# A change to a kernel

A Trainium2 kernel in raw Bass. Each change is traced through the code before it is run; then its result is given, and at the end why.

## The inputs

From the reference program:

~~~python
kernel_name = 'mk_perceiver_d2_seqx_r8_5d47d2'
~~~

The reference program's inputs, by name, type and shape:

~~~text
x: float32 [2, 128, 256]
ctx_2048: float32 [2, 2048, 256]
itok_BxS_0_1023: int32 [2, 128]
L0_xattn_W_kvc: float32 [256, 64]
L0_xattn_W_dq: float32 [256, 96]
L0_xattn_W_uq: float32 [96, 2048]
L0_xattn_W_qr: float32 [96, 1024]
L0_xattn_W_uk: float32 [64, 2048]
L0_xattn_W_kr: float32 [64, 64]
L0_xattn_W_uv: float32 [64, 2048]
L0_xattn_W_o: float32 [2048, 256]
L0_attn_W_in: float32 [1024, 256]
L0_attn_conv_w: float32 [512, 4]
L0_attn_conv_b: float32 [512]
L0_attn_W_x: float32 [160, 512]
L0_attn_W_dt: float32 [512, 128]
L0_attn_b_dt: float32 [512]
L0_attn_A_log: float32 [512, 16]
L0_attn_Dp: float32 [512]
L0_attn_W_out: float32 [256, 512]
L0_ffn_W1: float32 [1024, 256]
L0_ffn_W2: float32 [256, 1024]
L1_xattn_Wq: float32 [256, 256]
L1_xattn_bq: float32 [256]
L1_xattn_Wkv: float32 [256, 512]
L1_xattn_bkv: float32 [512]
L1_xattn_Wp: float32 [256, 256]
L1_xattn_bp: float32 [256]
L1_attn_weight_qkv: float32 [768, 256]
L1_attn_weight_out: float32 [256, 256]
L1_ffn_router_weight: float32 [8, 256]
L1_ffn_sh_gate: float32 [1024, 256]
L1_ffn_sh_up: float32 [1024, 256]
L1_ffn_sh_down: float32 [256, 1024]
L1_ffn_r_gate: float32 [128, 256]
L1_ffn_r_up: float32 [128, 256]
L1_ffn_r_down: float32 [256, 128]
~~~

## The kernel

This version passes the check below. Parts that the changes do not touch are left out, as marked.

~~~python
from contextlib import ExitStack
import concourse.bass as bass
from concourse import mybir
ALU = mybir.AluOpType
ACT = mybir.ActivationFunctionType
AX = mybir.AxisListType
F32 = mybir.dt.float32
BF16 = mybir.dt.bfloat16
F16 = mybir.dt.float16
U8 = mybir.dt.uint8
I32 = mybir.dt.int32
P = 128
B, L, D = 2, 128, 256
T = B * L
CH = D // P
NKEY = 2048
KEYS = B * NKEY
# ... lines 18 to 20 left out
H = 16
HD, KVC, QC, R = 128, 64, 96, 64
LOOKBACK = 8
WIN = LOOKBACK + 1
GQ = P // H
NG = T // GQ
GB = NG // B
GK = GQ * WIN
GK1 = GK + 1
MLA_SCALE = float((HD + R) ** -0.5)
# ... lines 31 to 35 left out
HW = D // H
PAIRS = H // 2
PR = 2 * 3 * HW
CK = 512
CT = CK // P
NC = KEYS // CK
KT = KEYS // P
QMAX = 127.0
# ... lines 44 to 50 stand in the diff
W3 = 2 * (CH * D + D) + CH * 3 * D + CH * D + 2 * CH * (FF + P) + (FT + 1) * D + CH * E
ARENA = 40400
KV_LINKS = 3
# ... lines 54 to 59 stand in the diff
    def __call__(self, ins):
# ... lines 61 to 67 stand in the diff
        def sem(name):
            return ctx.enter_context(nc.semaphore(name))
        def dram(name, shape, dt):
            return nc.dram_tensor(name, shape, dt).ap()
        ps = ctx.enter_context(nc.psum_tensor("ps", [P, 8, 512], F32))
        cst = sb("cst", [P, CST])
        ident, qcos, qsin = cst[:, 0:128], cst[:, 128:256], cst[:, 256:384]
        ones, negdiag, jidx = cst[:, 384:512], cst[:, 512:520], cst[:, 520:529]
# ... lines 76 to 84 left out
        w1 = sb("w1", [P, W1])
        vrow = sb("vrow", [P, PAIRS, KT * 2 * HW], F16)
        arena = sb("arena", [P, ARENA])
        at = [0]
        def phase(start=0):
            at[0] = start
        def take(shape, dt=F32, rows=P):
            n = 1
            for s in shape:
                n *= s
            words = n if dt in (F32, I32) else (n + 1) // 2 if dt in (BF16, F16) else n // 4
            a = arena[0:rows, at[0]:at[0] + words]
            at[0] += words
            assert at[0] <= ARENA, (at[0], ARENA)
            if dt != F32:
                a = a.bitcast(dt)
            if len(shape) > 1:
                names = "abcd"[:len(shape)]
# ... lines 103 to 120 stand in the diff
        w_o = take([H, D])
        w_vo = take([PAIRS, D])
        g_at = at[0]
        grow = take([B, WIN * D])
        r_at = at[0]
        rrow = take([B, WIN * 2 * R])
        gT_at = at[0]
        gT = take([CH, WIN, P])
        krow = take([B, WIN, 2 * KVC])
        kcat = take([B, WIN, P])
        qT = take([NG, H, GQ])
        q_cT = take([T])
        rq = take([2, 2, 2, T])
        rk = take([2, 2, 3, R])
# ... lines 135 to 142 left out
        kid = take([NG, WIN])
        ge = take([NG, WIN])
# ... lines 145 to 148 left out
        mT = take([B * CH])
        phase(g_at)
        pT = take([NG, P])
        phase(r_at)
# ... lines 153 to 162 stand in the diff
            taken[0] += n
            return w1[:, taken[0] - n:taken[0]]
        w_in = part(CH * 2 * DI).rearrange("p (c n) -> p c n", c=CH)
# ... lines 166 to 173 left out
        assert taken[0] == W1
        phase()
# ... lines 176 to 181 left out
        bcT = take([T], rows=2 * DS)
# ... lines 183 to 190 left out
        w2_at = at[0]
        w2 = take([W2])
        cx = take([CT, D])
        cT = take([CH, CK])
        kmx = take([CT * H])
        ksc = take([CT * H])
        krs = take([CT * H])
        vq_at = at[0]
        kb = take([CT, D])
        tq = take([CT * H, HW])
        kq = take([CT * H, HW])
        r1 = take([CT * H, HW])
        k3 = take([CT, H, 3, HW], BF16)
        ktc = take([PAIRS, CK], BF16, rows=PR)
# ... lines 205 to 208 left out
        phase(vq_at)
        vqb = take([CH, KEYS], BF16)
        w_f1 = w2[:, 0:CH * FF].rearrange("p (c n) -> p c n", c=CH)
        w_f2 = w2[:, CH * FF:CH * FF + FT * D].rearrange("p (c n) -> p c n", c=FT)
        phase()
        hq = take([FT, T])
        aT = take([FT, T])
        assert at[0] <= w2_at
        phase()
        kqs = take([2, KEYS + 2 * T], BF16, rows=PR)
# ... lines 219 to 223 left out
        oall = take([PAIRS, 4, HW])
        zall = take([PAIRS, 4])
# ... lines 226 to 231 left out
        tail_at = at[0]
        qz = take([PAIRS, 2, T], BF16, rows=PR)
        sqa = take([PAIRS, 8])
        hmask = take([2], rows=PR)
# ... lines 236 to 240 left out
        phase(tail_at)
        onrm = take([B, D])
        rz = take([PAIRS * 4])
# ... lines 244 to 261 left out
        w3_at = max(at[0], tail_at + 3100)
        phase(w3_at)
# ... lines 264 to 267 left out
        w3a = at[0] - w3_at
# ... lines 269 to 271 left out
        w_su = take([CH, FF + P])
        w_sd = take([FT + 1, D])
        w_rt = take([CH, E])
# ... lines 275 to 294 stand in the diff
        mla_done = sem("mla_done")
        ld_w2 = sem("ld_w2")
        cx_tr = sem("cx_tr")
# ... lines 298 to 314 left out
        st_out = sem("st_out")
        half = sem("half")
        ln_var = sem("ln_var")
# ... lines 318 to 324 stand in the diff
        krs_ready = sem("krs_ready")
        tq_ready = sem("tq_ready")
        k_int = sem("k_int")
# ... lines 328 to 331 left out
        mx_ready = sem("mx_ready")
        mx_scaled = sem("mx_scaled")
        nb_ready = sem("nb_ready")
# ... lines 335 to 353 stand in the diff
        xz_sb = sem("xz_sb")
        aneg_ready = sem("aneg_ready")
        conv = sem("conv")
# ... lines 357 to 385 left out
        te_ready = sem("te_ready")
        moe_gu = sem("moe_gu")
        moe_h = sem("moe_h")
# ... lines 389 to 400 stand in the diff
        xc_ready = sem("xc_ready")
        skip = sem("skip")
        kb_sb = sem("kb_sb")
# ... lines 404 to 416 left out
        kt_scr = dram("kt_scr", (PR, PAIRS, KEYS), BF16)
        kv_scr = dram("kv_scr", (T, WIN, KVC), F32)
        bc_scr = dram("bc_scr", (DS, 2, T), F32)
        def bank(k, at_, n, row=0, rows=P):
            return ps[row:row + rows, k, at_:at_ + n]
        block = ctx.enter_context(nc.Block())
        @block.sync
        def _(sp):
            sp.dma_start(seg_i[:, :], seg_d).then_inc(ld_seg, 16)
            sp.dma_start(xres[:, :, :], x_d).then_inc(ld_x, 16)
# ... lines 427 to 448 stand in the diff
            sp.dma_start(bc_scr.rearrange("s a t -> a s t"), bcT[0:2 * DS, :]).then_inc(st_bc, 16)
            sp.wait_ge(st_bc, 16)
            sp.wait_ge(mla_done, 1)
            sp.dma_start(w2[:, :], w2_d).then_inc(ld_w2, 16)
            with sp.Fori(0, NC) as i:
                key0, states = sp.snap(i * CK), [sp.snap(2 * i + s) for s in range(2)]
                sp.wait_ge(cx_tr, i + 1)
                sp.dma_start(cx[:, :, :], ctx_d[bass.ds(key0, CK), :].rearrange("(p t) d -> p t d", t=CT)).then_inc(ld_cx, 16)
# ... lines 457 to 465 left out
            sp.wait_ge(kt_stored, 16 * NC + 16)
            sp.dma_start(w3[:, 0:w3a], w3_d[:, 0:w3a]).then_inc(ld_w3a, 16)
            sp.dma_start(w3[:, w3a:W3], w3_d[:, w3a:W3]).then_inc(ld_w3b, 16)
# ... lines 469 to 474 left out
            def pair_values(it, kk, n):
                sp.dma_start(sqs[:, kk, :], sqa[:, bass.ds(n, 1), :].rearrange("q o n -> q (o n)")).then_inc(ld_sqs[kk], 16)
                sp.dma_start(vss[:, kk, :], vrow[:, bass.ds(n, 1), :].rearrange("k o n -> k (o n)")).then_inc(ld_vss[kk], 16)
# ... lines 478 to 488 left out
            sp.dma_start(out_d, xres[:, :, :]).then_inc(st_out, 16)
            sp.wait_ge(st_out, 16)
        @block.gpsimd
        def _(pool):
            pool.memset(neghalf[:, :], -0.5).then_inc(half, 1)
            pool.wait_ge(half, 1)
# ... lines 495 to 499 left out
            for b in range(B):
                pool.indirect_dma_start(grow[:, b, :], None, ctx_d, bass.IndirectOffsetOnAxis(ap=idx[:, b:b + 1], axis=0))\
                    .then_inc(got_rows[b], 16)
# ... lines 503 to 508 stand in the diff
                pool.wait_ge(ld_b[s], 16 * i + 16)
                pool.wait_ge(h_ready, 2 * i + s + 1)
                pool.tensor_tensor(dbx[:, s], u[:, :, :], bc[:, s, 0, :].unsqueeze(1).broadcast_to([P, ET, T]), ALU.mult)\
# ... lines 512 to 514 left out
            wide = [P, CT * H, HW]
            def scaled(i):
                pool.wait_ge(krs_ready, i + 1)
                pool.tensor_tensor(tq[:, :, :], kb.rearrange("p t (h d) -> p (t h) d", h=H),
                                   krs.unsqueeze(2).broadcast_to(wide), ALU.mult).then_inc(tq_ready, 1)
            def quantised(i):
                pool.wait_ge(k_int, i + 1)
                pool.tensor_tensor(kq[:, :, :], tq[:, :, :], ksc.unsqueeze(2).broadcast_to(wide), ALU.mult).then_inc(kq_ready, 1)
# ... lines 523 to 525 left out
            with pool.Fori(0, NC - 1) as i:
# ... lines 527 to 530 left out
            quantised(NC - 1)
            root(2)
            root(3)
            pool.wait_ge(pe_step, FF_OUT)
            pool.memset(hmask[0:PR, :], 1.0).then_inc(hmask_set, 1)
            pool.wait_ge(hmask_set, 1)
            pool.affine_select(out=hmask[0:PR, 0:1], in_=hmask[0:PR, 0:1], compare_op=ALU.is_ge, fill=0.0, base=PR // 2 - 1,
                               pattern=[[0, 1]], channel_multiplier=-1).then_inc(hmask_set, 1)
            pool.affine_select(out=hmask[0:PR, 1:2], in_=hmask[0:PR, 1:2], compare_op=ALU.is_ge, fill=0.0, base=-(PR // 2),
# ... lines 540 to 560 left out
        def _(act):
            link = Chain(act, act_chain)
            def columns(k):
                act.wait_ge(ln_tr, k + 1)
# ... lines 565 to 570 stand in the diff
                               bank(n, 0, 512, 0, QC).rearrange("p (h k) -> p h k", h=8), ACT.Copy).then_inc(wabs_sb, 1)
# ... lines 572 to 599 stand in the diff
                    act.activation(krow[:, b, 3 * f:3 * f + 3, 0:KVC],
                                   bank(6 + n % 2, 0, 3 * P).rearrange("p (j k) -> p j k", j=3)[:, :, 0:KVC], ACT.Copy)\
                       .then_inc(kc_sb, 1)
            for n in range(6):
# ... lines 604 to 619 stand in the diff
                               .rearrange("p (g r) -> p g r", g=4), ACT.Copy).then_inc(pt_sb, 1)
            columns(1)
            for m in range(4):
                act.wait_ge(xz, m + 1)
                if m < 2:
                    act.activation(xpad[:, 2 * m:2 * m + 2, :, DC - 1:LP], bank(m, 0, 512)
                                   .rearrange("p (t b l) -> p t b l", t=2, b=B), ACT.Copy).then_inc(xz_sb, 1)
                else:
                    act.activation(zT[:, (m - 2) * 512:(m - 1) * 512], bank(m, 0, 512), ACT.Copy).then_inc(xz_sb, 1)
            act.wait_ge(ld_w1, 16)
            link(act.activation(aneg[:, :, :], a_log, ACT.Exp))
            act.activation(aneg[:, :, :], aneg[:, :, :], ACT.Copy, scale=-1.0).then_inc(aneg_ready, 1)
            act.wait_ge(conv, 1)
            act.activation(th[:, :], acc.rearrange("p t n -> p (t n)"), ACT.Tanh, scale=0.5).then_inc(xc_tanh, 1)
            act.wait_ge(pe_step, DBC)
            act.activation(dtT[:, :], bank(4, 0, T), ACT.Copy).then_inc(dt_sb, 1)
            act.activation(bcT[0:2 * DS, :], bank(4, T, T, 0, 2 * DS), ACT.Copy).then_inc(dt_sb, 1)
            act.wait_ge(dlin_ps, 1)
            link(act.activation(th[:, :], acc.rearrange("p t n -> p (t n)"), ACT.Abs))
            link(act.activation(th[:, :], th[:, :], ACT.Exp, scale=-1.0))
# ... lines 640 to 642 left out
            def decay(i, s):
                act.wait_ge(h_ready, 2 * i + s + 1)
                for t in range(ET):
                    ins = act.activation(dA[:, s, t, :].rearrange("p (b l) -> p b l", b=B)[:, :, 1:L],
                                         delta[:, t, :].rearrange("p (b l) -> p b l", b=B)[:, :, 1:L], ACT.Exp,
                                         scale=aneg[:, t, bass.ds(2 * i + s, 1)])
# ... lines 649 to 652 left out
            def context_columns(i):
                act.wait_ge(cx_tr, i + 2)
                act.wait_ge(v_ps, 2 * i + 2)
                for c in range(CH):
                    act.activation(cT[:, c, :], bank(c, 0, CK), ACT.Copy).then_inc(cT_sb, 1)
# ... lines 658 to 662 left out
            def first_part(i):
                act.wait_ge(kq_ready, i + 2)
                act.wait_ge(ktc_tr, 4 * i + 1)
                act.activation(k3.rearrange("k t h a d -> k (t h) a d")[:, :, 0, :], kq[:, :, :], ACT.Copy).then_inc(k_hi, 1)
            def second_part(i):
                act.wait_ge(r1_ready, i + 1)
                act.activation(k3.rearrange("k t h a d -> k (t h) a d")[:, :, 1, :], r1[:, :, :], ACT.Copy).then_inc(k_hi, 1)
            def key_columns(i):
                for n in (0, 2):
# ... lines 672 to 674 left out
                    act.activation(ktc[:, 2 * n:2 * n + 2, :].rearrange("p a k -> p (a k)"),
                                   bank(4 + n % 2, 0, 512, 0, PR).bitcast(BF16), ACT.Copy).then_inc(ktc_sb[0], 1)
# ... lines 677 to 684 left out
            with act.Fori(0, NC - 1) as i:
# ... lines 686 to 693 left out
            first_part(NC - 1)
            second_part(NC - 1)
            key_columns(NC - 1)
            keys_out(NC - 1)
            act.wait_ge(vsc_ready, 1)
            for m in range(CH):
                act.activation(vT[:, m, :], vT[:, m, :], ACT.Identity, bias=cst[:, 529:530], scale=vrs[:, m:m + 1]).then_inc(v_round, 1)
            act.activation(th[:, :], zT[:, :], ACT.Tanh, scale=0.5).then_inc(z_tanh, 1)
# ... lines 702 to 713 left out
            def probabilities(it, j, half):
# ... lines 715 to 723 left out
                act.activation(out8[:, :, :, :, 0], s_sb[:, j % 2, keys].rearrange("q (n a w) -> q n a w", a=2, w=P), ACT.Exp,
                               bias=nb[:, j % 2:j % 2 + 1], scale=sqs[:, kk, j % 4:j % 4 + 1],
                               accum_out=zs[:, kk, half, j % 4:j % 4 + 1]).then_inc(p_ready, 1)
# ... lines 727 to 740 left out
            for half in range(2):
                probabilities(0, 0, half)
# ... lines 743 to 748 left out
            act.wait_ge(pe_step, ON_TR)
            for c in range(CH):
                act.activation(onT[:, c, :], bank(4, c * T, T), ACT.Copy, scale=vsc[:, c:c + 1]).then_inc(on_cols, 1)
            columns(4)
            act.wait_ge(pe_step, QKV)
            act.activation(q1[:, :], bank(2, 0, D), ACT.Copy, scale=HW ** -0.5).then_inc(q1_sb, 1)
            act.activation(orow[:, 0, :], bank(0, D, D), ACT.Copy).then_inc(oa_rows, 1)
# ... lines 756 to 758 left out
            act.activation(oaT.rearrange("p c t -> p (c t)"), bank(3, 0, 512), ACT.Copy).then_inc(oa_cols, 1)
# ... lines 760 to 762 left out
            for m in range(FT + 1):
# ... lines 764 to 766 left out
                act.activation(tg[:, m % 2, :], bank(m % 4, 0, T), ACT.Tanh, scale=0.5).then_inc(moe_t, 1)
        @block.vector
        def _(dve):
# ... lines 770 to 788 left out
            link(dve.tensor_scalar(base[:, :], segf[:, :], float(-LOOKBACK), float(NKEY - WIN), ALU.add, ALU.min))
            link(dve.tensor_scalar(base[:, :], base[:, :], 0.0, None, ALU.max))
            dve.tensor_copy(idx[:, B:2 * B], base[:, :])
            for b in range(B):
                ins = dve.tensor_scalar(idx[:, b:b + 1], base[:, b:b + 1], float(b * NKEY), None, ALU.add)
# ... lines 794 to 798 left out
            link(dve.tensor_scalar(baseg[:, :], low[:, :], float(NKEY - WIN), 0.0, ALU.min, ALU.max))
            wide = [P, NG, WIN]
            link(dve.tensor_tensor(kid, baseg.unsqueeze(2).broadcast_to(wide), jidx.unsqueeze(1).broadcast_to(wide), ALU.add))
            link(dve.tensor_tensor(ge, kid, low.unsqueeze(2).broadcast_to(wide), ALU.is_ge))
            link(dve.tensor_tensor(kid, kid, segh.unsqueeze(2).broadcast_to(wide), ALU.is_le))
# ... lines 804 to 807 left out
            full = [P, NG, WIN, GQ]
            link(dve.tensor_tensor(mask[:, :, 0:GK].rearrange("p g (j i) -> p g j i", j=WIN),
                                   ge.unsqueeze(3).broadcast_to(full),
                                   negdiag.unsqueeze(1).unsqueeze(1).broadcast_to(full), ALU.add))
            dve.tensor_copy(sc[:, :, GK:GK1], mask[:, :, GK:GK1])
            for p in range(PAIRS):
                dve.wait_ge(qpair, p + 1)
                four = [R, 2, B, L]
                cosb = qcos[R:2 * R, :].unsqueeze(1).unsqueeze(1).broadcast_to(four)
                sinb = qsin[R:2 * R, :].unsqueeze(1).unsqueeze(1).broadcast_to(four)
                r = rq[R:2 * R, p % 2]
                if p >= 2:
                    dve.wait_ge(qr_sb, p - 1)
# ... lines 821 to 830 stand in the diff
                    dve.wait_ge(got_rope[b], 16)
                dve.wait_ge(kc_sb, n + 1)
                if n >= 2:
                    dve.wait_ge(kr_sb, n - 1)
                r = rk[:, n % 2]
                raw = bank(6 + n % 2, 0, 3 * P).rearrange("p (j k) -> p j k", j=3)[:, :, KVC:2 * KVC]
                cs_ = rrow[:, b, :].rearrange("p (j k) -> p j k", j=WIN)[:, 3 * f:3 * f + 3, :]
                dve.tensor_tensor(r[:, 0], raw, cs_[:, :, 0:R], ALU.mult)
                dve.tensor_tensor(r[:, 1, :, 0:R // 2], raw[:, :, R // 2:R], cs_[:, :, R:R + R // 2], ALU.mult)
                ins = dve.tensor_tensor(r[:, 1, :, R // 2:R], raw[:, :, 0:R // 2], cs_[:, :, R + R // 2:2 * R], ALU.mult)
                ins.then_inc(kr_ps, 1)
                dve.wait_ge(kr_ps, n + 1)
                dve.tensor_tensor(krow[:, b, 3 * f:3 * f + 3, KVC:2 * KVC], r[:, 0], r[:, 1], ALU.add).then_inc(kr_sb, 1)
            for n in range(8):
# ... lines 845 to 847 left out
                if n % 4 == 3:
                    b = n // 4
                    s = sc[:, b * GB:(b + 1) * GB, :]
                    dve.wait_ge(sc_ps, n + 1)
# ... lines 852 to 861 stand in the diff
                link(dve.tensor_reduce(m, s, AX.X, ALU.add))
                link(dve.reciprocal(m, m))
                dve.tensor_tensor(s, s, m.unsqueeze(2).broadcast_to([P, GB, GK1]), ALU.mult).then_inc(probs, 1)
            for n in range(4):
                dve.wait_ge(pv0, n + 1)
                dve.tensor_copy(oT.rearrange("k p (g i) -> k g p i", i=GQ)[:, 8 * n:8 * n + 8],
                                bank(4 + n % 2, 0, 512).rearrange("k (g p i) -> k g p i", g=8, p=PAIRS)).then_inc(ot_sb, 1)
            dve.wait_ge(pe_step, MLA_OUT)
# ... lines 870 to 875 left out
            dve.wait_ge(ld_w1, 16)
# ... lines 877 to 895 left out
            dve.wait_ge(pe_step, DLIN)
# ... lines 897 to 912 left out
            def state(i, s):
# ... lines 914 to 920 left out
                dve.tensor_tensor(hc[:, s], hst[:, s, :].rearrange("p (t n) -> p t n", t=ET),
                                  bc[:, s, 1, :].unsqueeze(1).broadcast_to([P, ET, T]), ALU.mult).then_inc(hc_made, 1)
            k3v = k3.rearrange("k t h a d -> k (t h) a d")
            def scale_of(i):
                dve.wait_ge(kq_ready, i + 1)
                for n in range(2):
                    dve.wait_ge(k_ps, 2 * i + n + 1)
                    dve.tensor_tensor(kb[:, 2 * n:2 * n + 2, :], bank(2 + n, 0, 512).rearrange("p (t d) -> p t d", t=2),
                                      b_k.unsqueeze(1).broadcast_to([P, 2, D]), ALU.add).then_inc(kb_sb, 1)
# ... lines 930 to 971 left out
            dve.wait_ge(v_sb, 2 * NC + 2)
# ... lines 973 to 975 left out
            dve.wait_ge(pe_step, Y_DONE)
# ... lines 977 to 986 left out
            dve.wait_ge(pe_step, MIX_OUT)
# ... lines 988 to 997 left out
            dve.wait_ge(pe_step, FF_OUT)
# ... lines 999 to 1001 left out
            dve.wait_ge(pe_step, Q_PS)
# ... lines 1003 to 1016 left out
            dve.wait_ge(pe_step, Q_TR)
# ... lines 1018 to 1067 left out
            dve.wait_ge(o_read, 2 + PAIRS)
            link(dve.reciprocal(rz[:, :], zall.rearrange("q p u -> q (p u)")))
            for b in range(B):
                ins = dve.tensor_tensor(onrm[:, b, :].rearrange("q (p o d) -> q p o d", p=PAIRS, o=2),
                                        oall.rearrange("q p (o b) d -> q b p o d", b=B)[:, b],
                                        rz.rearrange("q (p o b) -> q b p o", o=2, b=B)[:, b].unsqueeze(3)
                                        .broadcast_to([P, PAIRS, 2, HW]), ALU.mult)
            ins.then_inc(on_rows, 1)
            dve.wait_ge(pe_step, X_OUT)
# ... lines 1077 to 1084 left out
            dve.tensor_tensor(s2[:, :, :], s2[:, :, :], m2.unsqueeze(1).broadcast_to([P, 2, H]), ALU.subtract).then_inc(e2_arg, 1)
# ... lines 1086 to 1088 left out
            link(dve.tensor_tensor(e2[:, :, :], e2[:, :, :], z2.unsqueeze(1).broadcast_to([P, 2, H]), ALU.mult))
            for m in range(2):
                ins = dve.tensor_tensor(pv2[:, m, :].rearrange("p (h d) -> p h d", d=HW),
                                        bank(m, D, D).rearrange("p (h d) -> p h d", d=HW),
                                        e2[:, m, :].unsqueeze(2).broadcast_to([P, H, HW]), ALU.mult)
# ... lines 1094 to 1103 left out
            dve.tensor_tensor(te[:, :, :], top[:, :, 0:2], top[:, :, 0:1].broadcast_to([P, B, 2]), ALU.subtract).then_inc(te_arg, 1)
# ... lines 1105 to 1107 left out
            link(dve.tensor_tensor(te[:, :, :], te[:, :, :], tz.unsqueeze(2).broadcast_to([P, B, 2]), ALU.mult))
# ... lines 1109 to 1122 left out
        def _(pe):
            def columns(k):
                pe.wait_ge(ln_rows, 2 * (k + 1))
                for c in range(CH):
                    for b in range(B):
                        mm = pe.transpose(bank(7, c * T + b * L, P), xn[:, b, c * P:(c + 1) * P], ident)
# ... lines 1129 to 1131 left out
            for h in range(H):
                pe.matmul(bank(h // 8, (h % 8) * KVC, KVC, 0, QC), w_uqT[:, h, :], w_ukT[:, h, :], start=True, stop=True)
            for c in range(CH):
# ... lines 1135 to 1183 stand in the diff
                    for j in range(3):
                        for c in range(CH):
                            mm = pe.matmul(bank(6 + n % 2, j * P, P), gT[:, c, 3 * f + j, :], w_kcat[:, c, :],
                                           start=(c == 0), stop=(c == CH - 1))
                    mm.then_inc(kpr, 1)
            for n in range(6):
                b, f = n // 3, n % 3
                pe.wait_ge(kc_sb, n + 1)
                pe.wait_ge(kr_sb, n + 1)
                pe.wait_ge(gt_sb, 10) if n < 2 else pe.wait_ge(kt_sb, n - 1)
# ... lines 1194 to 1205 stand in the diff
                pe.wait_ge(kt_sb, 3 if n < 4 else 6)
                if n >= 2:
                    pe.wait_ge(sc_ps, n - 1)
                for i in range(4):
                    g = 4 * n + i
                    q, b = g * GQ, g // GB
# ... lines 1212 to 1233 stand in the diff
                    mm = pe.transpose(bank(2 + n % 2, i * P, P, 0, GK1), sc[:, 4 * n + i, :], ident)
                mm.then_inc(pt_tr, 1)
# ... lines 1236 to 1242 stand in the diff
                        pr = pT[0:GK1, g, :].rearrange("k (p o i) -> k o p i", o=2, i=GQ)[:, o]
                        mm = pe.matmul(bank(4 + n % 2, i * 64, 64, o * KVC, KVC), kvg[0:GK1, g, :], pr, start=True, stop=True)
                mm.then_inc(pv0, 1)
            pe.wait_ge(ot_sb, 4)
            pe.wait_ge(wvo_sb, 4)
            for b in range(B):
                for p in range(PAIRS):
                    mm = pe.matmul(bank(0, b * D, D), oT[:, p, b * L:(b + 1) * L], w_vo[:, p, :],
                                   start=(p == 0), stop=(p == PAIRS - 1))
            mm.then_inc(pe_step, 1)
            columns(1)
            pe.wait_ge(ld_w1, 16)
# ... lines 1255 to 1273 left out
            for n in range(2):
                pe.matmul(bank(6 + n, 0, 512), ident, acc.rearrange("p t n -> p (t n)")[:, n * 512:(n + 1) * 512],
# ... lines 1276 to 1278 left out
            def state(i, s):
                pe.wait_ge(hc_made, 2 * i + s + 3)
                for n in range(2):
                    mm = pe.matmul(bank(6 + n, 0, 512), ident, hc[:, s].rearrange("p t n -> p (t n)")[:, n * 512:(n + 1) * 512],
# ... lines 1283 to 1288 left out
            def turned(i):
                pe.wait_ge(ld_cx, 16 * i + 16)
                pe.wait_ge(v_sb, 2 * i + 2)
                for t in range(CT):
                    for c in range(CH):
                        mm = pe.transpose(bank(c, t * P, P), cx[:, t, c * P:(c + 1) * P], ident)
                mm.then_inc(cx_tr, 1)
            def keys(i):
                pe.wait_ge(cT_sb, 2 * i + 2)
                pe.wait_ge(kb_sb, 2 * i + 2)
                for t in range(CT):
# ... lines 1300 to 1309 left out
            def key_columns(i, half):
                pe.wait_ge(k3_ready, i + 1)
                for n in (2 * half, 2 * half + 1):
                    pe.wait_ge(ktc_sb[n % 2], 2 * i + n // 2 + 1)
                    for o in range(2):
                        p = 2 * n + o
                        for t in range(CT):
                            dst = bank(4 + n % 2, 0, 512, 0, PR).bitcast(BF16)[:, (o * CT + t) * P:(o * CT + t + 1) * P]
# ... lines 1318 to 1337 left out
            for n in range(8):
# ... lines 1339 to 1342 left out
                else:
                    pe.wait_ge(v_sb, 2 * NC + 2)
# ... lines 1345 to 1349 left out
            pe.wait_ge(kb_sb, 2 * NC + 2)
# ... lines 1351 to 1465 left out
            for c in range(CH):
                for b in range(B):
                    mm = pe.transpose(bank(3, c * T + b * L, P), orow[:, b, c * P:(c + 1) * P], ident)
# ... lines 1469 to 1502 left out
def constants():
    import numpy as np
    half = R // 2
    inv = (1.0 / 10000.0 ** (np.arange(half, dtype=np.float32) / np.float32(half))).astype(np.float32)
    ang = np.arange(NKEY, dtype=np.float32)[:, None] * inv
    cos, sin = np.cos(ang).astype(np.float32), np.sin(ang).astype(np.float32)
    rope = np.concatenate([cos, cos, -sin, sin], 1)
    cst = np.zeros((P, CST), np.float32)
    cst[:, 0:128] = np.eye(P)
    cst[R:, 128:256] = rope[:L, 0:R].T
    cst[R:, 256:384] = rope[:L, R:].T
    cst[:, 384:512] = 1.0
    cst[:, 512:520] = np.where(np.arange(P)[:, None] % GQ == np.arange(GQ), 0.0, NEG)
    cst[:, 520:529] = np.arange(WIN)
    cst[:, 529] = MAGIC
    return cst, rope
def kernel(**inputs):
    import numpy as np
    import concourse.bacc as bacc
    from concourse.bass_utils import run_bass_kernel_spmd
    a = {k: np.asarray(v) for k, v in inputs.items()}
    def rows(w, n=P):
        return w.reshape(-1, n, w.shape[-1]).transpose(1, 0, 2).reshape(n, -1)
    def full(w):
        out = np.zeros((P, w.shape[1]), w.dtype)
        out[:w.shape[0]] = w
# ... lines 1529 to 1550 stand in the diff
        rows(a["L0_attn_W_in"].T), rows(a["L0_attn_W_x"].T), a["L0_attn_W_dt"].T, rows(a["L0_attn_W_out"].T),
        rows(a["L0_attn_conv_w"]), rows(a["L0_attn_conv_b"][:, None]), rows(a["L0_attn_b_dt"][:, None]),
        rows(a["L0_attn_Dp"][:, None]), rows(a["L0_attn_A_log"]), rows(a["L1_xattn_Wkv"]),
        over(a["L1_xattn_bkv"][:D]), rows(a["L1_xattn_bkv"][D:, None]),
    ], 1)
    w2 = np.concatenate([rows(a["L0_ffn_W1"].T), rows(a["L0_ffn_W2"].T)], 1)
    def beside(s, r):
        return np.concatenate([rows(s).reshape(P, CH, -1), rows(r).reshape(P, CH, -1)], 2).reshape(P, -1)
    w3 = np.concatenate([
        rows(a["L1_xattn_Wq"]), over(a["L1_xattn_bq"]), rows(a["L1_xattn_Wp"]), over(a["L1_xattn_bp"]),
        rows(a["L1_attn_weight_qkv"].T), rows(a["L1_attn_weight_out"].T),
        beside(a["L1_ffn_sh_gate"].T, a["L1_ffn_r_gate"].T), beside(a["L1_ffn_sh_up"].T, a["L1_ffn_r_up"].T),
        rows(a["L1_ffn_sh_down"].T), rows(a["L1_ffn_r_down"].T), rows(a["L1_ffn_router_weight"].T),
    ], 1)
    seg = a["itok_BxS_0_1023"].reshape(NG, GQ)
    cst, rope = constants()
    arrays = {
        "x": a["x"].transpose(1, 0, 2),
# ... lines 1569 to 1575 stand in the diff
    args = [nc.dram_tensor(k, v.shape, mybir.dt.from_np(v.dtype), kind="ExternalInput").ap() for k, v in arrays.items()]
    out = nc.dram_tensor("out", (P, B, D), F32, kind="ExternalOutput").ap()
    perceiver_kernel(nc, *args, out)
    r = run_bass_kernel_spmd(nc, [arrays], core_ids=[0])
    return np.asarray(r.results[0]["out"]).transpose(1, 0, 2)
~~~

## The check

Each version is built for the chip and then run in the instruction-level simulator with its race detector on. The run must end, and the outputs must be finite and agree with the reference within bounds. A version can fail by a data race, a semaphore race, a deadlock, NaN or inf, wrong values, a read of memory that it has not written, or a refusal by the build. The simulator fills memory that was never written with NaN and refuses most reads of bytes that still belong to an earlier tile.

## Change 1, to the kernel above

~~~diff
--- before.py
+++ after.py
@@ -44,7 +44,8 @@
 LN255 = 5.541263545158426
 E = 8
 CST = 530
-W0A = CH * QC + H * QC + H * KVC + H * 2 * R + H * R + CH * 2 * R + D + R
+W0A = H * QC + H * KVC + D + R
+W0Q = CH * QC + CH * 2 * R + H * R
 W0B = H * KVC + H * D
 W1 = CH * 2 * DI + ET * (DR + 2 * DS) + DI + ET * D + ET * (DC + 3 + DS) + CH * 2 * D + D + CH
 W2 = CH * FF + FT * D
@@ -54,6 +55,9 @@
 UNITS = B * H
 def unit(it, j):
     return it + j // 8, j % 8
+def adds(c):
+    per = NC // B
+    return c // per * (per - 1) + max(c % per, 1)
 class Chain:
     def __init__(self, engine, semaphore):
         self.engine, self.semaphore, self.n, self.off = engine, semaphore, 0, 0
@@ -61,7 +65,7 @@
         self.n += 1
         ins.then_inc(self.semaphore, 1)
         self.engine.wait_ge(self.semaphore, self.off + self.n)
-def perceiver_kernel(nc, x_d, seg_d, segrep_d, ctx_d, rope_d, cst_d, w0a_d, w0b_d, w1_d, w2_d, w3_d, out_d):
+def perceiver_kernel(nc, x_d, seg_d, segrep_d, ctx_d, rope_d, cst_d, w0a_d, w0q_d, w0b_d, w1_d, w2_d, w3_d, out_d):
     with ExitStack() as ctx:
         def sb(name, shape, dt=F32):
             return ctx.enter_context(nc.sbuf_tensor(name, shape, dt))
@@ -103,18 +107,20 @@
                 a = a.rearrange(f"p ({' '.join(names)}) -> p {' '.join(names)}",
                                 **{k: s for k, s in zip(names[1:], shape[1:])})
             return a
+        early = vrow.rearrange("k p n -> k (p n)").bitcast(F32)
+        csums = early[:, 0:B * CT * D].rearrange("k (b t d) -> k b t d", b=B, t=CT)
+        w0q = early[:, B * CT * D:B * CT * D + W0Q]
+        w_dq = w0q[:, 0:CH * QC].rearrange("p (c n) -> p c n", c=CH)
+        w_kcat = w0q[:, CH * QC:CH * (QC + 2 * R)].rearrange("p (c n) -> p c n", c=CH)
+        w_qr = w0q[:, CH * (QC + 2 * R):W0Q].rearrange("p (h n) -> p h n", h=H)
         phase()
-        w0a = take([W0A])
-        at[0] = 0
-        w_dq = take([CH, QC])
         w_uqT = take([H, QC])
         w_ukT = take([H, KVC])
+        w_kvcT = take([D])
+        w_kr = take([R])
+        w0a = arena[:, 0:W0A]
         w_qall = take([H, 2 * R])
         w_qrs = take([H, R])
-        w_kcat = take([CH, 2 * R])
-        w_kvcT = take([D])
-        w_kr = take([R])
-        assert at[0] == W0A
         w0b = take([W0B])
         at[0] -= W0B
         w_uvT = take([H, KVC])
@@ -153,10 +159,9 @@
         oT = take([PAIRS, T])
         phase(gT_at)
         kvg = take([NG, KVC])
-        phase(CH * QC)
+        phase()
         cs = take([2, CT, D])
-        msum = take([B, D], rows=1)
-        phase(CH * QC)
+        phase()
         kvm = take([NG, KVC], rows=1)
         taken = [0]
         def part(n):
@@ -275,20 +280,22 @@
         assert at[0] == w3_at + W3, (at[0] - w3_at, W3)
         w3 = arena[:, w3_at:w3_at + W3]
         pe_step = sem("pe_step")
-        (WABS, WVO, QLAT, MTR, MLAT, MLA_OUT, DBC, DLIN, Y_DONE, MIX_OUT, FF_OUT, Q_PS, Q_TR, ON_TR, X_OUT,
+        (WABS, QLAT, WVO, MTR, MLAT, MLA_OUT, DBC, DLIN, Y_DONE, MIX_OUT, FF_OUT, Q_PS, Q_TR, ON_TR, X_OUT,
          QKV, OA_TR, SA_OUT, LOGITS) = range(1, 20)
         ld_seg = sem("ld_seg")
         ld_x = sem("ld_x")
         ld_cst = sem("ld_cst")
         ld_segg = sem("ld_segg")
         ld_w0a = sem("ld_w0a")
-        ld_w0b = sem("ld_w0b")
+        ld_w0q = sem("ld_w0q")
         csum = sem("csum")
         ld_cs = [sem(f"ld_cs{k}") for k in range(2)]
-        ld_w1 = sem("ld_w1")
+        got_rope = [sem(f"got_rope{k}") for k in range(2)]
+        ld_w0b = sem("ld_w0b")
         kc_sb = sem("kc_sb")
         st_kv = sem("st_kv")
         ld_kvg = sem("ld_kvg")
+        ld_w1 = sem("ld_w1")
         kvm_ready = sem("kvm_ready")
         dt_sb = sem("dt_sb")
         st_bc = sem("st_bc")
@@ -318,7 +325,8 @@
         ln_rstd = sem("ln_rstd")
         idx_ready = sem("idx_ready")
         got_rows = [sem(f"got_rows{k}") for k in range(2)]
-        got_rope = [sem(f"got_rope{k}") for k in range(2)]
+        rq_ready = sem("rq_ready")
+        qr_sb = sem("qr_sb")
         u_ready = sem("u_ready")
         h_ready = sem("h_ready")
         kq_ready = sem("kq_ready")
@@ -335,19 +343,20 @@
         ln_tr = sem("ln_tr")
         ln_cols = sem("ln_cols")
         identb_ready = sem("identb_ready")
+        wq_made = sem("wq_made")
         wabs_sb = sem("wabs_sb")
-        wvo_sb = sem("wvo_sb")
         qlat_sb = sem("qlat_sb")
-        qpair = sem("qpair")
-        qa_sb = sem("qa_sb")
         kpr = sem("kpr")
         gt_tr = sem("gt_tr")
         gt_sb = sem("gt_sb")
+        qpair = sem("qpair")
+        qa_sb = sem("qa_sb")
         kt_tr = sem("kt_tr")
         kt_sb = sem("kt_sb")
-        mtr_sb = sem("mtr_sb")
+        wvo_sb = sem("wvo_sb")
         sc_ready = sem("sc_ready")
         sc_exp = sem("sc_exp")
+        mtr_sb = sem("mtr_sb")
         pt_tr = sem("pt_tr")
         pt_sb = sem("pt_sb")
         xz = sem("xz")
@@ -389,12 +398,10 @@
         moe_t = sem("moe_t")
         dve_chain = sem("dve_chain")
         ln_rows = sem("ln_rows")
-        qr_sb = sem("qr_sb")
         kr_sb = sem("kr_sb")
         kr_ps = sem("kr_ps")
         scored = sem("scored")
         sc_ps = sem("sc_ps")
-        msum_sb = sem("msum_sb")
         probs = sem("probs")
         pv0 = sem("pv0")
         ot_sb = sem("ot_sb")
@@ -427,22 +434,29 @@
             sp.dma_start(cst[:, :], cst_d).then_inc(ld_cst, 16)
             sp.dma_start(segg_i[:, :], segrep_d).then_inc(ld_segg, 16)
             sp.dma_start(w0a[:, :], w0a_d).then_inc(ld_w0a, 16)
-            sp.dma_start(w0b[:, :], w0b_d).then_inc(ld_w0b, 16)
-            sp.wait_ge(pe_step, WABS)
-            for c in range(NC):
+            sp.dma_start(w0q[:, :], w0q_d).then_inc(ld_w0q, 16)
+            def chunk(c):
                 if c >= 2:
-                    sp.wait_ge(csum, c - 1)
+                    sp.wait_ge(csum, adds(c - 2))
                 sp.dma_start(cs[:, c % 2], ctx_d[c * CK:(c + 1) * CK, :].rearrange("(p t) d -> p t d", t=CT))\
                   .then_inc(ld_cs[c % 2], 16)
-                if c == 1:
-                    sp.dma_start(w1[:, :], w1_d).then_inc(ld_w1, 16)
+            sp.wait_ge(pe_step, WABS)
+            sp.wait_ge(got_rope[1], 16)
+            chunk(0)
+            chunk(1)
+            sp.dma_start(w0b[:, :], w0b_d).then_inc(ld_w0b, 16)
             for b in range(B):
                 sp.wait_ge(kc_sb, 3 * b + 3)
                 sp.dma_start(kv_scr[b * L:(b + 1) * L, :, :], krow[:, b, :, 0:KVC]).then_inc(st_kv, 16)
+                chunk(2 * b + 2)
+                chunk(2 * b + 3)
             sp.wait_ge(st_kv, 32)
             for j in range(WIN):
                 sp.dma_start(kvg[j * GQ:(j + 1) * GQ, :, :], kv_scr[:, j, :].rearrange("(g i) k -> i g k", i=GQ))\
                   .then_inc(ld_kvg, 16)
+            chunk(6)
+            chunk(7)
+            sp.dma_start(w1[:, :], w1_d).then_inc(ld_w1, 16)
             sp.wait_ge(kvm_ready, 1)
             sp.dma_start(kvg[GK:GK1, :, :], kvm[:, :, :]).then_inc(ld_kvg, 16)
             sp.wait_ge(dt_sb, 2)
@@ -503,6 +517,22 @@
             for b in range(B):
                 pool.indirect_dma_start(rrow[:, b, :], None, rope_d, bass.IndirectOffsetOnAxis(ap=idx[:, B + b:B + b + 1], axis=0))\
                     .then_inc(got_rope[b], 16)
+            for b in range(B):
+                pool.wait_ge(got_rows[b], 16)
+                pool.wait_ge(got_rope[b], 16)
+            for p in range(PAIRS):
+                pool.wait_ge(rq_ready, p + 1)
+                r = rq[R:2 * R, p % 2]
+                pool.tensor_tensor(qT[R:2 * R, :, 2 * p:2 * p + 2, :], r[:, 0].rearrange("p o (g i) -> p g o i", i=GQ),
+                                   r[:, 1].rearrange("p o (g i) -> p g o i", i=GQ), ALU.add).then_inc(qr_sb, 1)
+            for c in range(NC):
+                b, k = c * B // NC, c % (NC // B)
+                pool.wait_ge(ld_cs[c % 2], 16 * (c // 2 + 1))
+                if k == 0:
+                    continue
+                if k > 1:
+                    pool.wait_ge(csum, adds(c) - 1)
+                pool.tensor_tensor(csums[:, b], cs[:, 0] if k == 1 else csums[:, b], cs[:, c % 2], ALU.add).then_inc(csum, 1)
             root(1)
             pool.wait_ge(u_ready, 1)
             def input_of(i, s):
@@ -565,6 +595,12 @@
                 act.activation(xnT.rearrange("p c t -> p (c t)"), bank(7, 0, 512), ACT.Copy).then_inc(ln_cols, 1)
             act.wait_ge(ld_cst, 16)
             act.activation(identb[:, :], ident, ACT.Copy).then_inc(identb_ready, 1)
+            act.wait_ge(ld_w0q, 16)
+            act.activation(w_qall[0:QC, :, KVC:2 * KVC], w_qr[0:QC, :, :], ACT.Copy).then_inc(wq_made, 1)
+            half = R // 2
+            for k in range(2):
+                act.activation(w_qrs[0:QC, :, k * half:(k + 1) * half], w_qr[0:QC, :, (1 - k) * half:(2 - k) * half], ACT.Copy)\
+                   .then_inc(wq_made, 1)
             act.wait_ge(pe_step, WABS)
             for n in range(2):
                 act.activation(w_qall[0:QC, 8 * n:8 * n + 8, 0:KVC],
@@ -572,28 +608,27 @@
             act.activation(w_kcat[:, :, KVC:2 * KVC], bank(2, 0, CH * R).rearrange("p (c r) -> p c r", c=CH), ACT.Copy)\
                .then_inc(wabs_sb, 1)
             columns(0)
-            act.wait_ge(pe_step, WVO)
-            for n in range(4):
-                act.activation(w_vo[:, 2 * n:2 * n + 2, :], bank(3 + n, 0, 512).rearrange("p (a n) -> p a n", a=2), ACT.Copy)\
-                   .then_inc(wvo_sb, 1)
             act.wait_ge(pe_step, QLAT)
             act.activation(q_cT[0:QC, :], bank(7, 0, T, 0, QC), ACT.Copy).then_inc(qlat_sb, 1)
+            def window_columns(b, f):
+                if b == 1 and f == 0:
+                    act.wait_ge(kpr, 3)
+                act.wait_ge(gt_tr, 5 * b + f + 1)
+                nj = 2 if f < 4 else 1
+                act.activation(gT.rearrange("p c j q -> p j c q")[:, 2 * f:2 * f + nj],
+                               bank(4 + (5 * b + f) % 2, 0, nj * 2 * P).rearrange("p (j c q) -> p j c q", j=nj, c=CH), ACT.Copy)\
+                   .then_inc(gt_sb, 1)
             for p in range(PAIRS):
                 act.wait_ge(qpair, p + 1)
                 act.activation(qT[0:KVC, :, 2 * p:2 * p + 2, :],
                                bank(p % 2, 0, 512, 0, KVC).rearrange("p (o g i) -> p g o i", o=2, i=GQ),
                                ACT.Copy).then_inc(qa_sb, 1)
-            fill = 0
+                if p >= 3:
+                    window_columns(0, p - 3)
             for b in range(B):
                 if b == 1:
-                    act.wait_ge(kpr, 3)
-                flat = gT.rearrange("p c j q -> p j c q")
-                for f in range(5):
-                    act.wait_ge(gt_tr, fill + 1)
-                    nj = 2 if f < 4 else 1
-                    act.activation(flat[:, 2 * f:2 * f + nj], bank(4 + fill % 2, 0, nj * 2 * P)
-                                   .rearrange("p (j c q) -> p j c q", j=nj, c=CH), ACT.Copy).then_inc(gt_sb, 1)
-                    fill += 1
+                    for f in range(5):
+                        window_columns(1, f)
                 for f in range(3):
                     n = 3 * b + f
                     act.wait_ge(kpr, n + 1)
@@ -604,16 +639,20 @@
                 act.wait_ge(kt_tr, n + 1)
                 act.activation(kcat[:, n // 3, 3 * (n % 3):3 * (n % 3) + 3, :],
                                bank(4 + n % 2, 0, 3 * P).rearrange("p (j k) -> p j k", j=3), ACT.Copy).then_inc(kt_sb, 1)
-            act.wait_ge(pe_step, MTR)
-            act.activation(mT[:, :], bank(6, 8, B * CH), ACT.Copy, scale=1.0 / NKEY).then_inc(mtr_sb, 1)
-            act.wait_ge(pe_step, MLAT)
-            act.activation(kvm.rearrange("p (b g) k -> p b g k", b=B),
-                           bank(6, 64, B * KVC, 0, 1).rearrange("p (b k) -> p b k", b=B).unsqueeze(2)
-                           .broadcast_to([1, B, GB, KVC]), ACT.Copy).then_inc(kvm_ready, 1)
+            act.wait_ge(pe_step, WVO)
+            for n in range(4):
+                act.activation(w_vo[:, 2 * n:2 * n + 2, :], bank(3 + n, 0, 512).rearrange("p (a n) -> p a n", a=2), ACT.Copy)\
+                   .then_inc(wvo_sb, 1)
             for b in range(B):
                 act.wait_ge(sc_ready, b + 1)
                 act.activation(sc[:, b * GB:(b + 1) * GB, :], sc[:, b * GB:(b + 1) * GB, :], ACT.Exp, scale=MLA_SCALE)\
                    .then_inc(sc_exp, 1)
+            act.wait_ge(pe_step, MTR)
+            act.activation(mT[:, :], bank(7, 8, B * CH), ACT.Copy, scale=1.0 / NKEY).then_inc(mtr_sb, 1)
+            act.wait_ge(pe_step, MLAT)
+            act.activation(kvm.rearrange("p (b g) k -> p b g k", b=B),
+                           bank(7, 64, B * KVC, 0, 1).rearrange("p (b k) -> p b k", b=B).unsqueeze(2)
+                           .broadcast_to([1, B, GB, KVC]), ACT.Copy).then_inc(kvm_ready, 1)
             for n in range(8):
                 act.wait_ge(pt_tr, n + 1)
                 act.activation(pT[0:GK1, 4 * n:4 * n + 4, :], bank(2 + n % 2, 0, 512, 0, GK1)
@@ -821,10 +860,8 @@
                 split = "p (o b l) -> p o b l"
                 dve.tensor_tensor(r[:, 0].rearrange("p o (b l) -> p o b l", b=B),
                                   bank(p % 2, 0, 512, R, R).rearrange(split, o=2, b=B), cosb, ALU.mult)
-                link(dve.tensor_tensor(r[:, 1].rearrange("p o (b l) -> p o b l", b=B),
-                                       bank(2 + p % 2, 0, 512, R, R).rearrange(split, o=2, b=B), sinb, ALU.mult))
-                dve.tensor_tensor(qT[R:2 * R, :, 2 * p:2 * p + 2, :], r[:, 0].rearrange("p o (g i) -> p g o i", i=GQ),
-                                  r[:, 1].rearrange("p o (g i) -> p g o i", i=GQ), ALU.add).then_inc(qr_sb, 1)
+                dve.tensor_tensor(r[:, 1].rearrange("p o (b l) -> p o b l", b=B),
+                                  bank(2 + p % 2, 0, 512, R, R).rearrange(split, o=2, b=B), sinb, ALU.mult).then_inc(rq_ready, 1)
             for n in range(6):
                 b, f = n // 3, n % 3
                 if f == 0:
@@ -852,10 +889,6 @@
                     link(dve.tensor_reduce(mx[:, b * GB:(b + 1) * GB], s, AX.X, ALU.max))
                     dve.tensor_tensor(s, s, mx[:, b * GB:(b + 1) * GB].unsqueeze(2).broadcast_to([P, GB, GK1]), ALU.subtract)\
                        .then_inc(sc_ready, 1)
-            for b in range(B):
-                dve.wait_ge(csum, 4 * b + 4)
-                link(dve.tensor_copy(msum[0:1, b, :], bank(6 + b, 0, D, 0, 1)))
-                dve.tensor_tensor(msum[0:1, b, :], bank(6 + b, D, D, 0, 1), msum[0:1, b, :], ALU.add).then_inc(msum_sb, 1)
             for b in range(B):
                 s, m = sc[:, b * GB:(b + 1) * GB, :], mx[:, b * GB:(b + 1) * GB]
                 dve.wait_ge(sc_exp, b + 1)
@@ -1135,49 +1168,44 @@
                 mm = pe.matmul(bank(2, c * R, R), w_kvcT[0:KVC, c * P:(c + 1) * P], w_kr[0:KVC, :], start=True, stop=True)
             mm.then_inc(pe_step, 1)
             columns(0)
-            pe.wait_ge(ld_w0b, 16)
-            for p in range(PAIRS):
-                for o in range(2):
-                    mm = pe.matmul(bank(3 + p // 2, (p % 2) * D, D, o * KVC, KVC), w_uvT[:, 2 * p + o, :], w_o[:, 2 * p + o, :],
-                                   start=True, stop=True)
-            mm.then_inc(pe_step, 1)
+            pe.wait_ge(ld_w0q, 16)
             pe.wait_ge(ln_cols, 1)
             for c in range(CH):
                 mm = pe.matmul(bank(7, 0, T, 0, QC), w_dq[:, c, :], xnT[:, c, :], start=(c == 0), stop=(c == CH - 1))
             mm.then_inc(pe_step, 1)
+            def window_columns(b, f):
+                if f == 0:
+                    pe.wait_ge(got_rows[b], 16)
+                n = 5 * b + f
+                if n >= 2:
+                    pe.wait_ge(gt_sb, n - 1)
+                for j in range(2 * f, min(2 * f + 2, WIN)):
+                    for c in range(CH):
+                        mm = pe.transpose(bank(4 + n % 2, ((j % 2) * CH + c) * P, P), grow[:, b, j * D + c * P:j * D + (c + 1) * P],
+                                          ident)
+                mm.then_inc(gt_tr, 1)
             pe.wait_ge(qlat_sb, 1)
+            pe.wait_ge(wq_made, 3)
             pe.wait_ge(wabs_sb, 3)
             for p in range(PAIRS):
                 if p >= 2:
                     pe.wait_ge(qa_sb, p - 1)
-                    pe.wait_ge(qr_sb, p - 1)
-                else:
-                    pe.wait_ge(wvo_sb, 1)
+                    pe.wait_ge(rq_ready, p - 1)
                 for o in range(2):
                     pe.matmul(bank(p % 2, o * T, T), w_qall[0:QC, 2 * p + o, :], q_cT[0:QC, :], start=True, stop=True)
                 for o in range(2):
                     mm = pe.matmul(bank(2 + p % 2, o * T, T, R, R), w_qrs[0:QC, 2 * p + o, :], q_cT[0:QC, :],
                                    start=True, stop=True)
                 mm.then_inc(qpair, 1)
-            fill = 0
-            for b in range(B):
-                pe.wait_ge(got_rows[b], 16)
-                for n in range(CH * WIN):
-                    if n % 4 == 0:
-                        if fill == 0:
-                            pe.wait_ge(wvo_sb, 4)
-                        if fill >= 2:
-                            pe.wait_ge(gt_sb, fill - 1)
-                    j, c = n // CH, n % CH
-                    mm = pe.transpose(bank(4 + fill % 2, (n % 4) * P, P), grow[:, b, j * D + c * P:j * D + (c + 1) * P], ident)
-                    if n % 4 == 3 or n == CH * WIN - 1:
-                        mm.then_inc(gt_tr, 1)
-                        fill += 1
+                if p >= 3:
+                    window_columns(0, p - 3)
+            for b in range(B):
+                if b == 1:
+                    for f in range(5):
+                        window_columns(1, f)
+                pe.wait_ge(gt_sb, 5 * b + 5)
                 for f in range(3):
-                    pe.wait_ge(gt_sb, fill)
                     n = 3 * b + f
-                    if n == 0:
-                        pe.wait_ge(qlat_sb, 1)
                     if n >= 2:
                         pe.wait_ge(kc_sb, n - 1)
                         pe.wait_ge(kr_ps, n - 1)
@@ -1194,12 +1222,6 @@
                 for j in range(3):
                     mm = pe.transpose(bank(4 + n % 2, j * P, P), krow[:, b, 3 * f + j, :], ident)
                 mm.then_inc(kt_tr, 1)
-            for c in range(NC):
-                pe.wait_ge(ld_cs[c % 2], 16 * (c // 2 + 1))
-                for t in range(CT // 2):
-                    mm = pe.matmul(bank(6 + c // 4, 0, 512, 0, 1), ones[:, 0:1], cs[:, c % 2, 2 * t:2 * t + 2, :],
-                                   start=(c % 4 == 0 and t == 0), stop=(c % 4 == 3 and t == CT // 2 - 1))
-                mm.then_inc(csum, 1)
             pe.wait_ge(qa_sb, PAIRS)
             pe.wait_ge(qr_sb, PAIRS)
             for n in range(8):
@@ -1212,22 +1234,31 @@
                     mm = pe.matmul(bank(n % 2, i * GK, GK), qT[:, g].rearrange("k h i -> k (h i)"), kcat[:, b, :, q % L:q % L + GQ],
                                    start=True, stop=True)
                 mm.then_inc(scored, 1)
-            pe.wait_ge(msum_sb, B)
+            pe.wait_ge(ld_w0b, 16)
+            pe.wait_ge(kt_sb, 6)
+            pe.wait_ge(kr_ps, 6)
+            for p in range(PAIRS):
+                for o in range(2):
+                    mm = pe.matmul(bank(3 + p // 2, (p % 2) * D, D, o * KVC, KVC), w_uvT[:, 2 * p + o, :], w_o[:, 2 * p + o, :],
+                                   start=True, stop=True)
+            mm.then_inc(pe_step, 1)
+            pe.wait_ge(csum, adds(NC - 1))
             for b in range(B):
                 for c in range(CH):
-                    mm = pe.matmul(bank(6, 8 + CH * b + c, 1), msum[0:1, b, c * P:(c + 1) * P], ones[0:1, 0:1],
-                                   start=True, stop=True)
+                    for t in range(CT):
+                        mm = pe.matmul(bank(7, 8 + CH * b + c, 1), csums[:, b, t, c * P:(c + 1) * P], ones[:, 0:1],
+                                       start=(t == 0), stop=(t == CT - 1))
             mm.then_inc(pe_step, 1)
             pe.wait_ge(mtr_sb, 1)
             for b in range(B):
                 for c in range(CH):
-                    mm = pe.matmul(bank(6, 64 + KVC * b, KVC, 0, 1), mT[:, CH * b + c:CH * b + c + 1], w_kcat[:, c, 0:KVC],
+                    mm = pe.matmul(bank(7, 64 + KVC * b, KVC, 0, 1), mT[:, CH * b + c:CH * b + c + 1], w_kcat[:, c, 0:KVC],
                                    start=(c == 0), stop=(c == CH - 1))
             mm.then_inc(pe_step, 1)
             for n in range(8):
                 pe.wait_ge(probs, 1 if n < 4 else 2)
                 if n < 2:
-                    pe.wait_ge(qr_sb, PAIRS)
+                    pe.wait_ge(wvo_sb, 4)
                 else:
                     pe.wait_ge(pt_sb, n - 1)
                 for i in range(4):
@@ -1236,7 +1267,8 @@
             pe.wait_ge(ld_kvg, 16 * (WIN + 1))
             for n in range(4):
                 pe.wait_ge(pt_sb, 2 * n + 2)
-                pe.wait_ge(kt_sb, 6) if n < 2 else pe.wait_ge(ot_sb, n - 1)
+                if n >= 2:
+                    pe.wait_ge(ot_sb, n - 1)
                 for i in range(8):
                     g = 8 * n + i
                     for o in range(2):
@@ -1529,22 +1561,21 @@
         return out
     def over(v):
         return np.broadcast_to(v, (P, v.shape[-1]))
-    def swap(w):
-        return np.concatenate([w[..., R // 2:], w[..., :R // 2]], -1)
     uq = a["L0_xattn_W_uq"].reshape(QC, H, HD)
     uk = a["L0_xattn_W_uk"].reshape(KVC, H, HD)
     uv = a["L0_xattn_W_uv"].reshape(KVC, H, HD)
     qr = a["L0_xattn_W_qr"].reshape(QC, H, R)
     kvc = rows(a["L0_xattn_W_kvc"]).reshape(P, CH, KVC)
     w0a = np.concatenate([
-        rows(a["L0_xattn_W_dq"]),
         uq.transpose(2, 1, 0).reshape(P, -1),
         uk.transpose(2, 1, 0).reshape(P, -1),
-        full(np.concatenate([np.zeros_like(qr), qr], 2).reshape(QC, -1)),
-        full(swap(qr).reshape(QC, -1)),
-        np.concatenate([kvc, np.zeros_like(kvc)], 2).reshape(P, -1),
         full(a["L0_xattn_W_kvc"].T),
         full(a["L0_xattn_W_kr"]),
+    ], 1)
+    w0q = np.concatenate([
+        rows(a["L0_xattn_W_dq"]),
+        np.concatenate([kvc, np.zeros_like(kvc)], 2).reshape(P, -1),
+        full(qr.reshape(QC, -1)),
     ], 1)
     w0b = np.concatenate([uv.transpose(2, 1, 0).reshape(P, -1), rows(a["L0_xattn_W_o"])], 1)
     w1 = np.concatenate([
@@ -1569,7 +1600,7 @@
         "seg": a["itok_BxS_0_1023"].T,
         "segg": np.broadcast_to(seg.T[None], (H, GQ, NG)).reshape(P, NG),
         "context": a["ctx_2048"].reshape(KEYS, D),
-        "rope": rope, "cst": cst, "w0a": w0a, "w0b": w0b, "w1": w1, "w2": w2, "w3": w3,
+        "rope": rope, "cst": cst, "w0a": w0a, "w0q": w0q, "w0b": w0b, "w1": w1, "w2": w2, "w3": w3,
     }
     arrays = {f"in_{k}": np.ascontiguousarray(v) for k, v in arrays.items()}
     nc = bacc.Bacc("TRN2", target_bir_lowering=False, num_devices=1)
~~~

### Trace

1. Hunks in order.
- `W0A` shrinks, `W0Q` is new; `adds(c)`; argument `w0q_d`.
- `early` views `vrow` as fp32 and holds `csums`, `w_dq`, `w_kcat`, `w_qr`. The arena starts with `w_uqT`, `w_ukT`, `w_kvcT`, `w_kr`; `cs` and `kvm` move to word 0; `msum` goes.
- `QLAT` and `WVO` swap numbers; semaphores `ld_w0q`, `rq_ready`, `wq_made` come, `msum_sb` goes.
- SP: `chunk(c)` loads spread among the `kv_scr` stores; `w0b` and `w1` load later.
- Pool: the rope add into `qT[R:2R]`; chunk sums into `csums`.
- ACT: builds `w_qall` and `w_qrs` from `w_qr`; `window_columns`; `w_vo` copies move after `kcat`; `mT` and `kvm` read bank 7, after the Exp.
- DVE: the add goes, `rq_ready` is raised; the `msum` block goes.
- PE: WVO moves after the scores, banks 3 to 6; transposes interleave with query pairs; means go to bank 7; waits change.
- Host: `w0q` is split out.

2. Space and aliases. `vrow` holds 8·32·32 = 8192 fp16, or 4096 words. `csums` takes 2048 and `W0Q` = 192+256+1024 = 1472, total 3520, so it fits. `W0A` = 1536+1024+256+64 = 2880. `cs` takes words 0 to 2048, over `w_uqT` and part of `w_ukT`, read only by the WABS matmuls; `sp.wait_ge(pe_step, WABS)` precedes `chunk(0)`. `kvm` also covers words 0 to 2048. Can its write meet a Pool read of `cs`? ACT waits `MLAT`, which PE raises after `pe.wait_ge(csum, adds(NC - 1))`, the last add. The later writer of `vrow` is left out.

3. `adds` with NC = 8, per = 4: c = 0..7 gives 1, 1, 2, 3, 4, 4, 5, 6. Pool adds at c = 1, 2, 3, 5, 6, 7, six increments, equal to `adds(7)`. `chunk(2)` overwrites slot 0 after `csum` ≥ 1, the add that read chunks 0 and 1. `chunk(4)` waits 2, the add of chunk 2. `chunk(5)` waits 3. `chunk(6)` waits 4, the add at c = 5 that reads chunk 4 in `cs[:, 0]`; `chunk(7)` waits 4 too. At c = 5 Pool has already waited `ld_cs[0]` ≥ 48 at c = 4. The Pool chain waits 1, 2, 4, 5 at c = 2, 3, 6, 7, each the previous add. Each `ld_cs` has one load in flight at a time, so its counts are unambiguous.

4. Cycle through SP? `chunk(2)`, `chunk(3)` follow `kc_sb` ≥ 3, which needs no `csum`. Pool reaches its sums after eight `rq_ready`, which need only `qpair` and `qr_sb` of p−2. `ld_w0b` is issued after `chunk(1)` with no wait on PE past WABS. `chunk(6)` and `chunk(7)` come before `sp.wait_ge(kvm_ready, 1)`. SP and Pool both wait on `got_rope`, one DMA per semaphore, full count 16. No cycle forms.

5. Rope add on Pool. Both inputs and the output are SBUF, partitions 64 to 127. `rq_ready` fires on the second DVE multiply, after the first on the same FIFO queue. DVE's reuse of `rq[p % 2]` keeps `dve.wait_ge(qr_sb, p - 1)`. PE reuses banks p%2 and 2+p%2 after `rq_ready` p−1, raised by the last DVE reader. At p = 0 bank 2 was read by the copy counted in `wabs_sb` 3, which PE waits for. ACT reads rows 0:64 and DVE rows 64:128 of bank p%2, different quadrants.

6. New weights. `w_qall[0:QC, :, 64:128]` and both halves of `w_qrs` (k = 0 takes columns 32:64, k = 1 takes 0:32, the old `swap`) are written by three copies, and PE waits `wq_made` 3. `w_qall[..., 0:64]` and `w_kcat[..., 64:128]` are written later on ACT, after its `ld_w0q` wait. Of `w_qall` and `w_qrs` only rows 0:QC are read, so nothing unwritten in them is touched.

7. `window_columns`. At p = 3, PE raises `qpair` 4 and transposes n = 0 into bank 4; p = 5 gives n = 2, waiting `gt_sb` 1, which ACT produces at its own p = 3. Offsets `((j % 2) * CH + c) * P` equal the old `(n % 4) * P`. Batch 1 overwrites `gT` after `kpr` 3. `gt_sb` 5 and 10 guard the projections. Bank 7 is rewritten at n = 1 after `qlat_sb` 1, waited earlier.

8. WVO banks. Bank 3 was last read at `rq_ready` 8, implied by `qr_sb` 8. Banks 4, 5 are covered by `kt_sb` 6. Bank 6 is covered by `kc_sb` 6 and `kr_ps` 6. ACT copies banks 3 to 6 in order and raises `wvo_sb` 1 to 4. `pt` transposes into banks 2, 3 wait `wvo_sb` 4, and `pv0` into banks 4, 5 follows them, which also covers the removed `kt_sb` 6.

9. Bank 7 for the means. The last readers, ACT and DVE at n = 5, are covered by `kc_sb` 6 and `kr_ps` 6. PE waits `csum` 6 and goes on without `wvo_sb`, but writes only bank 7 while ACT reads 3 to 6. The four groups use columns 8 to 11 one after another. By the Trainium skill, "PSUM — Partial Sum Buffer", a first matmul clears the bank's bits but not its data, and each earlier group is already complete, so the sums stand. MLAT writes columns 64 to 192 after `mtr_sb` 1. The sum over t and 128 partitions covers 2048 keys per batch, matching `1.0 / NKEY`.

10. ACT order against DVE and PE. ACT waits WVO, then `sc_ready`, which needs only the scores. DVE no longer waits `csum`, so `probs` follows `sc_exp`. ACT then waits MTR; PE reaches it without ACT. `kvg` overlays `gT` and is loaded after `st_kv` 32, hence after `kc_sb` 6 and `kpr` 6. The two `st_kv` stores are waited only at 32. `columns(1)` rewrites bank 7 after `pv0`, which waited `ld_kvg` 160 and so `kvm_ready`.

11. Removed waits. `wvo_sb` 1 and 4 guarded banks that WVO no longer fills early; bank 4 at n = 0 has no earlier printed user. `root(1)` now follows the Pool sums, which depend on nothing later. The `ld_w1` readers keep their waits. The first `act.wait_ge(pe_step, WVO)` needs value 3, raised by the moved block, and the order WABS, QLAT, WVO, MTR, MLAT matches PE's increments.

12. Weighing. No printed line yields a fault. The riskiest new access is the ACT write of `kvm` over `cs` slot bytes and the reload of those slots, closed by `pe.wait_ge(csum, adds(NC - 1))` and `sp.wait_ge(csum, adds(c - 2))`. The remaining exposure is Pool's read of `r[:, 0]` on the second multiply's increment. The forecast is a pass.

Verdict before the run: it passes the check (chance of passing: 72 in 100).

### Result

The version failed with a data race.

~~~text
RaceCondition: Serialization hazard (Pool instruction with Q7 core 0 reading SBUF partitions 64-79 then Pool instruction with Q7 core 4 reading SBUF partitions 64-79): the earlier instruction is Pool instruction #19 and engine Pool is only synchronized with Pool instructions through #17 when the current instruction issues; two Q7 cores both reading, or both writing, the same 16 SBUF partitions at the same time can corrupt data and hang the Pool engine (seen on trn2 hardware). Make the Pool engine wait for the earlier instruction's completion before it issues the current one.
Earlier instruction:
I-290 :  PL TensorTensor wait:S[rq_ready]>=8 out=[dt.float32@arena_set+2612656:[[40400, 64], [128, 32], [1, 16]]] in=[dt.float32@arena_set+2617920:[[40400, 64], [8, 32], [256, 2], [1, 8]], dt.float32@arena_set+2618432:[[40400, 64], [8, 32], [256, 2], [1, 8]]] op=AluOpType.add  update:S[qr_sb]++1
Current instruction:
I-293 :  PL TensorTensor wait:S[ld_cs1]>=16 out=[dt.float32@vrow_set:[[4096, 128], [1, 1024]]] in=[dt.float32@arena_set:[[40400, 128], [1, 1024]], dt.float32@arena_set+1024:[[40400, 128], [1, 1024]]] op=AluOpType.add  update:S[csum]++1
~~~

## Trying a fix

The message pairs two Pool reads of partitions 64-79. The earlier, #19, is the rope add of p = 7, which waits `rq_ready` 8. Its operands start at partition 64, so Q7 core 0 has 64-79. The current one is the chunk sum at c = 1: it waits only `ld_cs[1]` 16 and starts at partition 0, so core 4 has 64-79. The wait for `rq_ready` 8 reaches back through `dve.wait_ge(qr_sb, 6)` at p = 7 to the add of p = 5, which is #17; #18 and #19 stay uncovered. The change moved the rope adds to Pool and set full-height sums behind them. Pool must see all eight adds complete before c = 1. One wait for `qr_sb` 8 between the loops does that; the sums among themselves share one start partition.

~~~diff
--- before.py
+++ after.py
@@ -526,4 +526,5 @@
                 pool.tensor_tensor(qT[R:2 * R, :, 2 * p:2 * p + 2, :], r[:, 0].rearrange("p o (g i) -> p g o i", i=GQ),
                                    r[:, 1].rearrange("p o (g i) -> p g o i", i=GQ), ALU.add).then_inc(qr_sb, 1)
+            pool.wait_ge(qr_sb, PAIRS)
             for c in range(NC):
                 b, k = c * B // NC, c % (NC // B)
~~~

`qr_sb` gets exactly eight increments, one per rope add, so the wait covers #18 and #19 and no later increment can disturb it. No cycle arises: the adds need `rq_ready` only, and PE and DVE reach all eight pairs without `csum`. The first rope add follows `rq_ready` 1, likely behind the first `root`. Later sums and `root(1)` likely start at partition 0. What remains is a fault that the early stop hid, in the new weight aliases or bank order. Chance of passing: 84 in 100.

The patched version passed the check.

The run confirms that the added wait closes the reported hazard and that no further fault shows in the simulator; it does not test the patched version on a chip. The patch cures the fault. It gives up the overlap of the first chunk sum with the last rope adds and keeps every part of the change. The forecast's words on `root` rest on left-out lines; no other printed place is shown to need mending.

## Why change 1 failed

The deciding rule comes from the message: two Q7 cores must not both read, or both write, the same 16 partitions at once, even where no bytes are shared. The Trainium skill, "GPSIMD Engine Reference", warns that consecutive Pool instructions are no barrier between cores. Before the change the rope add ran on DVE and the sums on PE. The message reports corruption and hangs on trn2; a chip was not run.

The trace in hindsight. Step 5 noted "Both inputs and the output are SBUF, partitions 64 to 127" and then looked only at DVE, PE and ACT, not at other Pool work. Step 3 listed the Pool chain waits at c = 2, 3, 6, 7 without noting that c = 1 has no wait on earlier Pool work. Step 4's "Pool reaches its sums after eight `rq_ready`" is true of when the sums may issue and serves its search for a cycle; it does not show that the last add is complete by then, and no step asked.

Step 12's "No printed line yields a fault" is false. The space sums and `adds` values recount correctly. The exposure named there, reading `r[:, 0]` on the second multiply's increment, is not the reported fault: before the change the add on DVE also waited on the second multiply alone, and the patched version, which keeps that order, passed the check.

To carry over. When work moves onto Pool, compare the partition range of each new instruction with those of the Pool instructions that may still be running when it issues or starts. Where the start partition differs and the ranges overlap, look for a wait, direct or through another engine, that shows the earlier instruction complete, even if no bytes are shared.
